# A change to a kernel

A Trainium2 kernel in raw Bass. Each change is traced through the code before it is run; then its result is given, and at the end why.

## The kernel

This version passes the check below. Parts that the changes do not touch are left out, as marked.

~~~python
import concourse.bass as bass
from concourse import mybir
from contextlib import ExitStack
def flamingo_gated_layer(
    nc: bass.Bass,
    x: bass.AP,
    ctx_img: bass.AP,
    g_xattn: bass.AP,
    g_ffn: bass.AP,
    Wq: bass.AP,
    bq: bass.AP,
    Wk: bass.AP,
# ... lines 13 to 23 left out
):
    fp32, f32r = mybir.dt.float32, mybir.dt.float32r
    i32, u32 = mybir.dt.int32, mybir.dt.uint32
# ... lines 27 to 29 left out
    P = 128
    B, S, D = x.shape
    LKV, DI = ctx_img.shape[1], ctx_img.shape[2]
    H = 16
    DK = D // H
    SCALE = float(DK) ** -0.5
    E, F2, _ = w12.shape
    F = F2 // 2
    TOPK = 2
    T = B * S
    CAP = -(-T * TOPK * 5 // (4 * E))
    EPS = 1e-5
    CLAMP = 10000.0
    KD = D // P
    KI = DI // P
    HG = H // KD
    TB = 2 * P
    NB = T // TB
    NBB = NB // B
    NT = CAP // P
    SB = 2 * P
    NSB = CAP // SB
    FC = 2 * P
    NCH = F // FC
    NU12 = 2 * FC // P
    NU3 = FC // P
# ... lines 56 to 62 stand in the diff
    with ExitStack() as whole:
        def sem(name):
            return whole.enter_context(nc.semaphore(name))
        stepped = {name: sem(f"stepped_{name}") for name in ("pool", "dve", "sp")}
        def wait_apart(eng, name, semaphore, value):
# ... lines 68 to 73 stand in the diff
                return stage.enter_context(nc.sbuf_tensor(name, shape, dt))
            upper = sb("upper", [P, P])
            ones = sb("ones", [P, P])
            zeros = sb("zeros", [P, 2 * ROW])
            expert_id = sb("expert_id", [P, E])
            neg_half = sb("neg_half", [P, 2])
            tok_count = sb("tok_count", [P, 2])
# ... lines 81 to 83 left out
            bv_row = sb("bv_row", [1, D])
            gamma_b = sb("gamma_b", [P, D])
# ... lines 86 to 88 left out
            wq_hi, wq_lo = (sb(f"wq_{h}", [P, KD, D], f32r) for h in ("hi", "lo"))
            wo_hi, wo_lo = (sb(f"wo_{h}", [P, KD, D], f32r) for h in ("hi", "lo"))
            k_hi, k_lo = ([sb(f"k_{h}{b}", [P, KD, HG * LKV], f32r) for b in range(B)] for h in ("hi", "lo"))
            v_hi, v_lo = ([sb(f"v_{h}{b}", [P, H, P], f32r) for b in range(B)] for h in ("hi", "lo"))
            xin = sb("xin", [P, 2, D])
            xT_hi, xT_lo = (sb(f"xT_{h}", [P, KD, TB], f32r) for h in ("hi", "lo"))
            qT_hi, qT_lo = (sb(f"qT_{h}", [P, KD, TB], f32r) for h in ("hi", "lo"))
            probs = [sb(f"probs{a}", [P, H, LKV]) for a in range(2)]
            pT_hi, pT_lo = (sb(f"pT_{h}", [P, H, TB], f32r) for h in ("hi", "lo"))
            aT_hi, aT_lo = (sb(f"aT_{h}", [P, KD, TB], f32r) for h in ("hi", "lo"))
# ... lines 99 to 117 left out
            chosen = sb("chosen", [P, 2, E])
            before = sb("before", [P, 2, E])
# ... lines 120 to 124 left out
            prep_loaded = sem("prep_loaded")
            consts_ready, prep_pe, prep_act, prep_dve, prep_pool = (
                sem(n) for n in ("consts_ready", "prep_pe", "prep_act", "prep_dve", "prep_pool"))
            zero_filled = sem("zero_filled")
            xin_loaded, xres_loaded, x1_stored = sem("xin_loaded"), sem("xres_loaded"), sem("x1_stored")
            w_ready, w_free = ([sem(f"{n}{i}") for i in range(2)] for n in ("w_ready", "w_free"))
            s_ready, s_free = sem("s_ready"), sem("s_free")
            pt_ready, pt_free = sem("pt_ready"), sem("pt_free")
            xhi_ready, qhi_ready, ahi_ready, pthi_ready = (
                sem(n) for n in ("xhi_ready", "qhi_ready", "ahi_ready", "pthi_ready"))
            max_ready, rs_ready, pn_ready = sem("max_ready"), sem("rs_ready"), sem("pn_ready")
            stats1_ready, rstd1_ready, xn_ready = sem("stats1_ready"), sem("rstd1_ready"), sem("xn_ready")
# ... lines 137 to 142 stand in the diff
            def unit(n, kind):
                if isinstance(n, int) and n == 0:
                    return {X: 2, Q: 3}[kind]
                at = 7 * n - 3 + kind
                if isinstance(n, int) and n >= NB - 1:
                    at = 7 * (NB - 1) - 3 + 5 * (n - NB + 1) + [V, O, N, L, C].index(kind)
                return at
            def steps(eng, step):
                step(0, 0, 0)
                step(1, 0, 0)
                with eng.Fori(2, NBB) as n:
# ... lines 154 to 161 left out
            with nc.Block() as block:
                @block.sync
                def _(sp):
                    def prep(dst, src, **kw):
                        sp.dma_start(dst, src, **kw).then_inc(prep_loaded, 16)
# ... lines 167 to 187 left out
                    sp.wait_ge(prep_pe, 2)
# ... lines 189 to 359 left out
                def _(dve):
# ... lines 361 to 365 left out
                    def settle():
                        wait_apart(dve, "dve", dve_done, state["base"] + state["k"])
# ... lines 368 to 463 left out
                    def step(n, b_s, b_v):
# ... lines 465 to 542 left out
                        if prior:
                            dve.wait_ge(chosen_ready, n)
                            for a in range(2):
                                dve.wait_ge(w_ready[a], unit(n, C) + 1)
                                nc.vector.tensor_tensor(prod[:, a, :, :], onehot[:, a, :, :],
                                                        bank[6 + a][:, 0:E].unsqueeze(1).to_broadcast([P, TOPK, E]),
                                                        ALU.mult).then_inc(w_free[a], 1)
# ... lines 550 to 567 left out
                            nc.vector.tensor_tensor(slot[:, :, :], slotf[:, :, :], over[:, :, :], ALU.add)\
                              .then_inc(slot_ready, 1)
                            done(nc.vector.tensor_scalar(tok_count[:, :], tok_count[:, :], float(-TB), None, ALU.add))
                        if has(n, 2):
                            stats1(n + 2)
                    def counted(n, b_s, b_v):
                        if isinstance(n, int) and n == 0:
                            step(n, b_s, b_v)
                            state["after0"] = state["base"] + state["k"]
                            return
                        late = max(0, n - (NB - 2)) if isinstance(n, int) else 0
                        state["base"], state["k"] = state["after0"] + PER_STEP * (n - 1) - STATS1 * late, 0
# ... lines 580 to 585 stand in the diff
                        n, at = 3 * len(pairs), 0
                        for (s_hi, s_lo), (m_hi, m_lo) in pairs:
                            for st, mv in ((s_hi, m_hi), (s_hi, m_lo), (s_lo, m_hi)):
                                last = nc.tensor.matmul(out_ap, st, mv, start=(at == 0), stop=(at == n - 1))
                                at += 1
                        return last
                    pe.wait_ge(prep_loaded, 16 * N_PREP)
                    pe.wait_ge(consts_ready, 2)
                    for b in range(B):
                        for k in range(KI):
                            nc.tensor.transpose(bank[b][:, k * P:(k + 1) * P], row[:, b, k * P:(k + 1) * P], ident[:, :])
                    for k in range(KD):
                        a, c = divmod(k, KD // 2)
                        last = nc.tensor.transpose(bank[2][:, k * E:(k + 1) * E],
                                                   row[0:E, a, DI + c * P:DI + (c + 1) * P], ident[0:E, 0:E])
                    last.then_inc(prep_pe, 1)
                    pe.wait_ge(prep_dve, 1)
                    ctxT = xnT
                    for b in range(B):
# ... lines 605 to 610 left out
                        last = nc.tensor.matmul(bank[6 + b][:, :], ones[0:1, :], bv_row[:, :], start=False, stop=True)
                    last.then_inc(prep_pe, 1)
                    pe.wait_ge(prep_dve, 3)
                    def transposes_x(blk, at):
                        pe.wait_ge(xn_ready, 2 * blk + 2)
                        for i in range(2):
                            if at is not None:
                                pe.wait_ge(w_free[i], at)
                            for kk in range(2):
                                for a in range(2):
                                    last = nc.tensor.transpose(bank[6 + i][:, kk * TB + a * P:kk * TB + (a + 1) * P],
                                                               xin[:, a, (2 * i + kk) * P:(2 * i + kk + 1) * P], ident[:, :])
                            last.then_inc(w_ready[i], 1)
                    def queries(blk, at):
                        pe.wait_ge(w_free[0], at)
                        pe.wait_ge(w_free[1], at)
                        for m in range(KD):
# ... lines 628 to 631 left out
                            if m % 2:
                                last.then_inc(w_ready[i], 1)
# ... lines 634 to 650 left out
                    def step(n, b_s, b_v):
# ... lines 652 to 657 left out
                        if prior:
                            pe.wait_ge(pt_free, 8 * n)
                            for i in range(2):
# ... lines 661 to 666 left out
                                last.then_inc(w_ready[i], 1)
# ... lines 668 to 684 left out
                        if prior:
                            for a in range(2):
                                pe.wait_ge(row_ready, 2 * (n - 1) + a + 1)
                                pe.wait_ge(w_free[a], unit(n, N))
                                for k in range(KD):
                                    last = nc.tensor.transpose(bank[6 + a][:, k * P:(k + 1) * P],
                                                               row[:, a, k * P:(k + 1) * P], ident[:, :])
                                last.then_inc(w_ready[a], 1)
                            for a in range(2):
                                pe.wait_ge(w_free[a], unit(n, L))
                                for k in range(KD):
                                    last = nc.tensor.matmul(bank[6 + a][:, 0:E], xnT[:, a, k, :], rwT[:, k, :],
                                                            start=(k == 0), stop=(k == KD - 1))
                                last.then_inc(w_ready[a], 1)
                        if has(n, 0):
                            probs_T(n, 1)
                        if prior:
                            pe.wait_ge(chosen_ready, n)
                            for a in range(2):
                                pe.wait_ge(w_free[a], unit(n, C))
                                nc.tensor.matmul(bank[6 + a][:, 0:E], upper[:, :], chosen[:, a, :], start=True, stop=False)
# ... lines 706 to 711 stand in the diff
            raw12 = [sb(f"raw12_{i}", [P, NU12, D]) for i in range(2)]
# ... lines 713 to 769 stand in the diff
                    def load_weights(e, c, par):
                        src12 = w12.rearrange("e (h c r p) d -> h e c p r d", h=2, c=NCH, p=P)
                        for half in range(2):
                            sp.dma_start(raw12[par][:, half * NU3:(half + 1) * NU3, :],
                                         src12[half, bass.ds(e, 1), c, :, :, :].rearrange("e p r d -> (e p) r d"))\
                              .then_inc(raw12_loaded[par], 16)
                        src3 = w3.rearrange("e (k p) (c f) -> e c p k f", p=P, f=FC)[bass.ds(e, 1), c, :, :, :]
                        sp.dma_start(raw3[par][:, :, :], src3.rearrange("e p k f -> (e p) k f"))\
                          .then_inc(raw3_loaded[par], 16)
                    load_weights(0, 0, 0)
# ... lines 780 to 923 stand in the diff
                        n, at = 3 * len(pairs), 0
                        for (s_hi, s_lo), (m_hi, m_lo) in pairs:
                            for st, mv in ((s_hi, m_hi), (s_hi, m_lo), (s_lo, m_hi)):
# ... lines 927 to 1012 stand in the diff
_OUTS = [((2, 2048, 512), 'float32')]
def kernel(**inputs):
    import numpy as _np
    import concourse.bacc as _bacc
    from concourse import mybir as _mybir
    from concourse.bass_utils import run_bass_kernel_spmd as _run
    nc = _bacc.Bacc("TRN2", target_bir_lowering=False, num_devices=1)
    arrays, args = {}, []
    for name in _INS:
        a = _np.ascontiguousarray(inputs[name])
        arrays[f"in_{name}_dram"] = a
        args.append(nc.dram_tensor(f"in_{name}_dram", a.shape, _mybir.dt.from_np(a.dtype), kind="ExternalInput").ap())
    for i, (shape, dtype) in enumerate(_OUTS):
        dt = _mybir.dt.from_np(_np.dtype(dtype))
        args.append(nc.dram_tensor(f"out_{i}_dram", shape, dt, kind="ExternalOutput").ap())
# ... lines 1028 to 1030 left out
~~~

## The check

Each version is built for the chip and then run in the instruction-level simulator with its race detector on. The run must end, and the outputs must be finite and agree with the reference within bounds. A version can fail by a data race, a semaphore race, a deadlock, NaN or inf, wrong values, a read of memory that it has not written, or a refusal by the build. The simulator fills memory that was never written with NaN and refuses most reads of bytes that still belong to an earlier tile.

## Change 1, to the kernel above

~~~diff
--- before.py
+++ after.py
@@ -56,7 +56,6 @@
     NU = NU12 + NU3
     ROW = D + 8
     C_TOK, C_W0, C_W1, C_IDX = D, D + 1, D + 2, D + 3
-    XR = 5
     x_tok = x.rearrange("b s d -> (b s) d")
     out_tok = out.rearrange("b s d -> (b s) d")
     xbuf = nc.dram_tensor("expert_rows", [E * CAP, ROW], fp32, kind="Internal").ap()
@@ -68,6 +67,7 @@
             eng.wait_ge(semaphore, value)
             eng.sem_inc(stepped[name], 1)
         ident = whole.enter_context(nc.sbuf_tensor("ident", [P, P], fp32))
+        counts = whole.enter_context(nc.sbuf_tensor("counts", [1, E], i32))
         bank = [whole.enter_context(nc.psum_tensor(f"bank{i}", [P, 512], fp32)) for i in range(8)]
         with ExitStack() as stage:
             def sb(name, shape, dt=fp32):
@@ -137,6 +137,7 @@
             stats2_ready, rstd2_ready, row_ready = sem("stats2_ready"), sem("rstd2_ready"), sem("row_ready")
             xb_ready, gap_ready, e1_ready = sem("xb_ready"), sem("gap_ready"), sem("e1_ready")
             chosen_ready, slot_ready, scattered = sem("chosen_ready"), sem("slot_ready"), sem("scattered")
+            sums_ready, counts_ready = sem("sums_ready"), sem("counts_ready")
             dve_done, pool_done = sem("dve_done"), sem("pool_done")
             N_PREP = 14
             V, X, O, Q, N, L, C = range(7)
@@ -580,6 +581,10 @@
                         step(n, b_s, b_v)
                         assert state["k"] == PER_STEP - (0 if has(n, 2) else STATS1), state["k"]
                     steps(dve, counted)
+                    settle()
+                    nc.vector.tensor_copy(chosen[:, 0, :], before[:, 0, :]).then_inc(sums_ready, 1)
+                    dve.wait_ge(counts_ready, 1)
+                    nc.vector.tensor_copy(counts[:, :], bank[0][0:1, 0:E])
                 @block.tensor
                 def _(pe):
                     def passes(out_ap, pairs):
@@ -706,6 +711,8 @@
                                 nc.tensor.matmul(bank[6 + a][:, 0:E], ones[:, :], before[:, a, :], start=False, stop=True)\
                                   .then_inc(w_ready[a], 1)
                     steps(pe, step)
+                    pe.wait_ge(sums_ready, 1)
+                    nc.tensor.matmul(bank[0][:, 0:E], ones[:, :], chosen[:, 0, :], start=True, stop=True).then_inc(counts_ready, 1)
         with ExitStack() as stage:
             def sb(name, shape, dt=fp32):
                 return stage.enter_context(nc.sbuf_tensor(name, shape, dt))
@@ -713,57 +720,82 @@
             raw3 = [sb(f"raw3_{i}", [P, KD, FC]) for i in range(2)]
             w12_hi, w12_lo = ([sb(f"w12_{h}{i}", [P, KD, NU12, P], f32r) for i in range(2)] for h in ("hi", "lo"))
             w3_hi, w3_lo = ([sb(f"w3_{h}{i}", [P, NU3, D], f32r) for i in range(2)] for h in ("hi", "lo"))
-            xrow = [sb(f"xrow{i}", [P, D]) for i in range(XR)]
+            xrow = sb("xrow", [P, NT, ROW])
             xT_hi, xT_lo = (sb(f"slotsT_{h}", [P, KD, CAP], f32r) for h in ("hi", "lo"))
             silu = [sb(f"silu{i}", [P, SB]) for i in range(2)]
             h32 = [sb(f"h32_{i}", [P, SB]) for i in range(2)]
-            h_hi, h_lo = ([sb(f"h_{h}{i}", [P, NU3, SB], f32r) for i in range(2)] for h in ("hi", "lo"))
+            h_hi, h_lo = ([sb(f"h_{h}{i}", [P, NU3, SB], f32r) for i in range(3)] for h in ("hi", "lo"))
             yacc = sb("yacc", [P, NT, D])
             yout = sb("yout", [P, NT, D])
-            meta = sb("meta", [P, NT, 4])
             first_is_e = sb("first_is_e", [P, NT])
             wdiff = sb("wdiff", [P, NT])
             wslot = sb("wslot", [P, NT])
             token = sb("token", [P, NT], i32)
             e_now = sb("e_now", [P, 1])
             raw12_loaded, raw3_loaded = ([sem(f"{n}_loaded{i}") for i in range(2)] for n in ("raw12", "raw3"))
-            xrow_loaded = [sem(f"xrow_loaded{i}") for i in range(XR)]
-            tp_ready = sem("tp_ready")
-            whi_ready, wlo_ready = sem("whi_ready"), sem("wlo_ready")
-            xThi_ready, xTlo_ready = sem("slotsT_hi_ready"), sem("slotsT_lo_ready")
+            xrow_loaded = sem("xrow_loaded")
+            tp_ready, hi_done, lo_done = sem("tp_ready"), sem("hi_done"), sem("lo_done")
             g_ready, u_ready = sem("g_ready"), sem("u_ready")
             silu_ready, h32_ready = sem("silu_ready"), sem("h32_ready")
             hhi_ready, hlo_ready = sem("hhi_ready"), sem("hlo_ready")
             y_ready, y_added = sem("y_ready"), sem("y_added")
             yout_ready, yout_free = sem("yout_ready"), sem("yout_free")
-            meta_loaded, weights_ready, added = sem("meta_loaded"), sem("weights_ready"), sem("added")
-            idx_done = sem("idx_done")
+            weights_ready, added, idx_done = sem("weights_ready"), sem("added"), sem("idx_done")
             GB, UB, YB, TBK = bank[0:2], bank[2:4], bank[4:6], bank[6:8]
             STEPS = NSB * NU3
+            BT = SB // P
             UNITS = NU * NCH + NT
-            ECH = E * NCH
-            def chunk_order(c):
-                order = []
-                for s in range(NSB):
-                    for j in range(NU3):
-                        order.append(("G1", s, j))
-                        if s == 0:
-                            order += [("U", 2 * j, 0), ("U", 2 * j + 1, 0)]
-                        if s == 1:
-                            order.append(("U", NU12 + j, 0))
-                    if c == NCH - 1:
-                        order += [("X", 2 * s, 0), ("X", 2 * s + 1, 0)]
-                    if s:
-                        order.append(("G2", s - 1, 0))
-                order.append(("G2", NSB - 1, 0))
-                return order
-            steps_before = lambda e, c: (e * NCH + c) * STEPS
-            tiles_before = lambda e, c: (e * NCH + c) * NT
-            def tp_at(e, c, u=None, t=None):
-                at = NU + NT + e * UNITS + c * NU
-                if t is None:
-                    return at + u + (2 if c == NCH - 1 and u >= NU12 else 0)
-                return at + t + (NU12 if t < 2 else NU)
+            hbuf = lambda s: 0 if s == 0 else 1 + s % 2
+            def blocks(eng, n_e, g1, g2, skip, end):
+                g1(0)
+                def level(s):
+                    def tail():
+                        if s < NSB:
+                            skip(s, NSB - s)
+                        g2(0, max(0, s - 2))
+                        if s > 1:
+                            g2(s - 1, s - 1)
+                        if s < NSB:
+                            end(s, NSB - s)
+                    if s == NSB:
+                        tail()
+                        return
+                    with eng.If(n_e > s * SB):
+                        g1(s)
+                        if s >= 2:
+                            g2(s - 1, s - 2)
+                        level(s + 1)
+                    with eng.Else():
+                        tail()
+                level(1)
+            def experts(eng, chunk):
+                with eng.Fori(0, E) as e:
+                    n_e = eng.value_load(counts[0:1, bass.ds(e, 1)], min_val=0, max_val=T)
+                    chunk(e, 0, 0, 0, n_e, True, False)
+                    with eng.Fori(0, NCH // 2 - 1) as pair:
+                        for i in (1, 2):
+                            chunk(e, pair * 2 + i, i % 2, pair + 1, n_e, False, False)
+                    chunk(e, NCH - 1, (NCH - 1) % 2, NCH // 2, n_e, False, True)
+            steps_before = lambda e, c: e * (NCH * STEPS) + c * STEPS
+            tiles_before = lambda e, c: e * (NCH * NT) + c * NT
+            units_ahead = NU + BT
+            def units_before(e, c, first):
+                return e * UNITS + units_ahead if first else e * UNITS + c * NU + (units_ahead + NT - BT)
+            def slots_at(t):
+                return NU12 + (t if t < BT else t - BT)
+            def w3_at(u, first, last):
+                return u + (NT - BT if first else BT if last else 0)
+            def units_of(s, j, first, last):
+                units = []
+                if s == 0:
+                    units += [("U", u, u) for u in (2 * j, 2 * j + 1)]
+                    if j == NU3 - 1 and (first or last):
+                        units += [("X", t, slots_at(t)) for t in (range(BT, 2 * BT) if first else range(BT))]
+                elif first and s < NSB - 1:
+                    t = BT * (s + 1) + j
+                    units.append(("X", t, slots_at(t)))
+                return units
+            ahead = [("U", u) for u in range(NU12)] + [("X", t) for t in range(BT)] + [("U", u) for u in range(NU12, NU)]
             with nc.Block() as block:
                 @block.sync
                 def _(sp):
@@ -780,144 +812,158 @@
                     load_weights(0, 1, 1)
                     with sp.Fori(0, E - 1) as e:
                         for c in range(NCH):
-                            sp.wait_ge(whi_ready, (e * NCH + c + 1) * NU)
+                            sp.wait_ge(tp_ready, units_before(e, c, c == 0))
                             load_weights(e + (c + 2) // NCH, (c + 2) % NCH, c % 2)
                     for c in range(NCH - 1):
-                        sp.wait_ge(whi_ready, ((E - 1) * NCH + c + 1) * NU)
+                        sp.wait_ge(tp_ready, units_before(E - 1, c, c == 0))
                         load_weights(E - 1 if c + 2 < NCH else 0, (c + 2) % NCH, c % 2)
                 @block.gpsimd
                 def _(pool):
-                    def load_slots(e, t):
-                        r = t % XR
-                        pool.dma_start(xrow[r][:, :], xbuf[bass.ds(e * CAP + t * P, P), 0:D]).then_inc(xrow_loaded[r], 16)
+                    def load_slots(e):
+                        pool.dma_start(xrow[:, :, :], xbuf[bass.ds(e * CAP, CAP), :].rearrange("(t p) c -> p t c", p=P))\
+                            .then_inc(xrow_loaded, 16)
                     nc.gpsimd.memset(e_now[:, :], 0.0).then_inc(idx_done, 1)
-                    pool.sem_inc(yout_free, NT)
-                    for t in range(NT):
-                        if t >= XR:
-                            wait_apart(pool, "pool", xTlo_ready, t - XR + 1)
-                        load_slots(0, t)
+                    pool.sem_inc(yout_free, 1)
+                    load_slots(0)
                     def expert(e, nxt):
-                        pool.dma_start(meta[:, :, :],
-                                       xbuf[bass.ds(e * CAP, CAP), D:D + 4].rearrange("(t p) c -> p t c", p=P))\
-                            .then_inc(meta_loaded, 16)
-                        wait_apart(pool, "pool", xTlo_ready, NT * (e + 1))
-                        for t in range(XR):
-                            load_slots(nxt, t)
-                        wait_apart(pool, "pool", meta_loaded, 16 * (e + 1))
+                        n_e = pool.value_load(counts[0:1, bass.ds(e, 1)], min_val=0, max_val=T)
+                        wait_apart(pool, "pool", xrow_loaded, 16 * (e + 1))
                         wait_apart(pool, "pool", idx_done, 3 * e + 1)
-                        nc.gpsimd.tensor_scalar(token[:, :], meta[:, :, 0], -1.0, float(T), ALU.mult, ALU.add)
-                        nc.gpsimd.tensor_scalar(first_is_e[:, :], meta[:, :, 3], e_now[:, 0:1], None, ALU.is_equal)
-                        nc.gpsimd.tensor_tensor(wdiff[:, :], meta[:, :, 1], meta[:, :, 2], ALU.subtract).then_inc(idx_done, 1)
+                        nc.gpsimd.tensor_scalar(token[:, :], xrow[:, :, C_TOK], -1.0, float(T), ALU.mult, ALU.add)
+                        nc.gpsimd.tensor_scalar(first_is_e[:, :], xrow[:, :, C_IDX], e_now[:, 0:1], None, ALU.is_equal)
+                        nc.gpsimd.tensor_tensor(wdiff[:, :], xrow[:, :, C_W0], xrow[:, :, C_W1], ALU.subtract)\
+                          .then_inc(idx_done, 1)
                         pool.wait_ge(idx_done, 3 * e + 2)
                         nc.gpsimd.tensor_tensor(wdiff[:, :], wdiff[:, :], first_is_e[:, :], ALU.mult).then_inc(idx_done, 1)
                         pool.wait_ge(idx_done, 3 * e + 3)
-                        nc.gpsimd.tensor_tensor(wslot[:, :], wdiff[:, :], meta[:, :, 2], ALU.add).then_inc(weights_ready, 1)
+                        nc.gpsimd.tensor_tensor(wslot[:, :], wdiff[:, :], xrow[:, :, C_W1], ALU.add).then_inc(weights_ready, 1)
                         nc.gpsimd.tensor_scalar_add(e_now[:, :], e_now[:, :], 1.0).then_inc(idx_done, 1)
-                        for t in range(NT):
-                            if t < XR:
-                                wait_apart(pool, "pool", xTlo_ready, NT * (e + 1) + t + 1)
-                                load_slots(nxt, t + XR)
+                        wait_apart(pool, "pool", tp_ready, units_before(e, 0, True) + NU12 + NT - BT)
                         wait_apart(pool, "pool", idx_done, 3 * e + 4)
-                        for t in range(NT):
-                            wait_apart(pool, "pool", yout_ready, NT * (e + 1) + t + 1)
+                        load_slots(nxt)
+                        def add_rows(t, rows):
                             nc.gpsimd.indirect_dma_start(
                                 out=out_tok, out_offset=bass.IndirectOffsetOnAxis(ap=token[:, t:t + 1], axis=0),
-                                in_=yout[:, t, :], in_offset=None, bounds_check=T - 1, oob_is_err=False,
+                                in_=yout[:, rows, :], in_offset=None, bounds_check=T - 1, oob_is_err=False,
                                 compute_op=ALU.add).then_inc(added, 16)
+                        def scatter(s, place):
+                            for tt in range(BT):
+                                wait_apart(pool, "pool", yout_ready, NT * (e + 1) + BT * place + tt + 1)
+                                add_rows(BT * s + tt, BT * s + tt)
+                        def end(s, left):
+                            pool.sem_inc(yout_ready, BT * left)
+                            for t in range(BT * s, NT):
+                                add_rows(t, 0)
+                        blocks(pool, n_e, lambda s: None, scatter, lambda s, left: None, end)
                         wait_apart(pool, "pool", added, 16 * NT * (e + 1))
-                        pool.sem_inc(yout_free, NT)
+                        pool.sem_inc(yout_free, 1)
                     with pool.Fori(0, E - 1) as e:
                         expert(e, e + 1)
                     expert(E - 1, 0)
                 @block.scalar
                 def _(act):
-                    def w_hi(par, u, at):
+                    def hi_half(kind, i, par, at):
                         act.wait_ge(tp_ready, at + 1)
-                        if u < NU12:
-                            dst, src = w12_hi[par][:, :, u, :], TBK[u % 2][:, :].rearrange("p (k f) -> p k f", k=KD)
+                        src = TBK[i % 2][:, :]
+                        if kind == "X":
+                            dst, src = xT_hi[:, :, i * P:(i + 1) * P], src.rearrange("p (k t) -> p k t", k=KD)
+                        elif i < NU12:
+                            dst, src = w12_hi[par][:, :, i, :], src.rearrange("p (k f) -> p k f", k=KD)
                         else:
-                            dst, src = w3_hi[par][:, u - NU12, :], TBK[u % 2][:, :]
-                        nc.scalar.copy(dst, src).then_inc(whi_ready, 1)
-                    def slots_hi(t, at):
-                        act.wait_ge(tp_ready, at + 1)
-                        nc.scalar.copy(xT_hi[:, :, t * P:(t + 1) * P], TBK[t % 2][:, :].rearrange("p (k t) -> p k t", k=KD))\
-                          .then_inc(xThi_ready, 1)
+                            dst = w3_hi[par][:, i - NU12, :]
+                        nc.scalar.copy(dst, src).then_inc(hi_done, 1)
                     act.sem_inc(yout_ready, NT)
-                    for u in range(NU):
-                        w_hi(0, u, u)
-                    for t in range(NT):
-                        slots_hi(t, NU + t)
-                    with act.Fori(0, E) as e:
-                        for c in range(NCH):
-                            for what, i, j in chunk_order(c):
-                                q = i * NU3 + j
-                                if what == "G1":
-                                    at = steps_before(e, c) + q
-                                    act.wait_ge(g_ready, at + 1)
-                                    if c or q >= 2:
-                                        act.wait_ge(h32_ready, at - 1)
-                                    nc.scalar.activation(silu[q % 2][:, :], GB[q % 2][:, 0:SB], ACT.Silu).then_inc(silu_ready, 1)
-                                    act.wait_ge(h32_ready, at + 1)
-                                    nc.scalar.copy(h_hi[i % 2][:, j, :], h32[q % 2][:, :]).then_inc(hhi_ready, 1)
-                                elif what == "U":
-                                    w_hi((c + 1) % 2, i, tp_at(e, c, u=i))
-                                elif what == "X":
-                                    slots_hi(i, tp_at(e, c, t=i))
-                                elif c == NCH - 1:
-                                    if i == 0:
-                                        act.wait_ge(weights_ready, e + 1)
-                                        act.wait_ge(yout_free, NT * (e + 1))
-                                    for t in (2 * i, 2 * i + 1):
-                                        act.wait_ge(y_added, tiles_before(e, c) + t + 3)
-                                        nc.scalar.activation(yout[:, t, :], yacc[:, t, :], ACT.Copy,
-                                                             scale=wslot[:, t:t + 1]).then_inc(yout_ready, 1)
+                    for at, (kind, i) in enumerate(ahead):
+                        hi_half(kind, i, 0, at)
+                    def chunk(e, c, par, half, n_e, first, last):
+                        units = units_before(e, c, first)
+                        def g1(s):
+                            for j in range(NU3):
+                                q = s * NU3 + j
+                                at = steps_before(e, c) + q
+                                act.wait_ge(g_ready, at + 1)
+                                nc.scalar.activation(silu[q % 2][:, :], GB[q % 2][:, 0:SB], ACT.Silu).then_inc(silu_ready, 1)
+                                act.wait_ge(h32_ready, at + 1)
+                                nc.scalar.copy(h_hi[hbuf(s)][:, j, :], h32[q % 2][:, :]).then_inc(hhi_ready, 1)
+                                for kind, i, place in units_of(s, j, first, last):
+                                    hi_half(kind, i, 1 - par, units + place)
+                        def g2(s, place):
+                            if last:
+                                if place == 0:
+                                    act.wait_ge(weights_ready, e + 1)
+                                    act.wait_ge(yout_free, e + 1)
+                                for tt in range(BT):
+                                    t = BT * s + tt
+                                    act.wait_ge(y_added, tiles_before(e, c) + BT * place + tt + 3)
+                                    nc.scalar.activation(yout[:, t, :], yacc[:, t, :], ACT.Copy,
+                                                         scale=wslot[:, t:t + 1]).then_inc(yout_ready, 1)
+                        def skip(s, left):
+                            act.sem_inc(g_ready, NU3 * left)
+                            act.sem_inc(h32_ready, NU3 * left)
+                            if first and left > 1:
+                                act.sem_inc(tp_ready, BT * (left - 1))
+                        blocks(act, n_e, g1, g2, skip, lambda s, left: None)
+                        for u in range(NU12, NU):
+                            hi_half("U", u, 1 - par, units + w3_at(u, first, last))
+                    experts(act, chunk)
                 @block.vector
                 def _(dve):
-                    def w_lo(par, u, count):
-                        dve.wait_ge(whi_ready, count)
-                        if u < NU12:
-                            dst, src = w12_lo[par][:, :, u, :], TBK[u % 2][:, :].rearrange("p (k f) -> p k f", k=KD)
-                            hi = w12_hi[par][:, :, u, :]
+                    def lo_half(kind, i, par, at):
+                        dve.wait_ge(hi_done, at + 1)
+                        src = TBK[i % 2][:, :]
+                        if kind == "X":
+                            cols = slice(i * P, (i + 1) * P)
+                            dst, hi, src = xT_lo[:, :, cols], xT_hi[:, :, cols], src.rearrange("p (k t) -> p k t", k=KD)
+                        elif i < NU12:
+                            dst, hi, src = w12_lo[par][:, :, i, :], w12_hi[par][:, :, i, :], src.rearrange("p (k f) -> p k f", k=KD)
                         else:
-                            dst, src, hi = w3_lo[par][:, u - NU12, :], TBK[u % 2][:, :], w3_hi[par][:, u - NU12, :]
-                        nc.vector.tensor_tensor(dst, src, hi.bitcast(fp32), ALU.subtract).then_inc(wlo_ready, 1)
-                    def slots_lo(t, count):
-                        dve.wait_ge(xThi_ready, count)
-                        cols = slice(t * P, (t + 1) * P)
-                        nc.vector.tensor_tensor(xT_lo[:, :, cols], TBK[t % 2][:, :].rearrange("p (k t) -> p k t", k=KD),
-                                                xT_hi[:, :, cols].bitcast(fp32), ALU.subtract).then_inc(xTlo_ready, 1)
-                    dve.sem_inc(y_added, 2)
-                    for u in range(NU):
-                        w_lo(0, u, u + 1)
-                    for t in range(NT):
-                        slots_lo(t, t + 1)
-                    with dve.Fori(0, E) as e:
-                        for c in range(NCH):
-                            for what, i, j in chunk_order(c):
-                                q = i * NU3 + j
-                                if what == "G1":
-                                    at = steps_before(e, c) + q
-                                    dve.wait_ge(u_ready, at + 1)
-                                    dve.wait_ge(silu_ready, at + 1)
-                                    nc.vector.tensor_tensor(h32[q % 2][:, :], silu[q % 2][:, :], UB[q % 2][:, 0:SB], ALU.mult)\
-                                      .then_inc(h32_ready, 1)
-                                    dve.wait_ge(hhi_ready, at + 1)
-                                    nc.vector.tensor_tensor(h_lo[i % 2][:, j, :], h32[q % 2][:, :],
-                                                            h_hi[i % 2][:, j, :].bitcast(fp32), ALU.subtract).then_inc(hlo_ready, 1)
-                                elif what == "U":
-                                    w_lo((c + 1) % 2, i, (e * NCH + c + 1) * NU + i + 1)
-                                elif what == "X":
-                                    slots_lo(i, NT * (e + 1) + i + 1)
+                            dst, hi = w3_lo[par][:, i - NU12, :], w3_hi[par][:, i - NU12, :]
+                        nc.vector.tensor_tensor(dst, src, hi.bitcast(fp32), ALU.subtract).then_inc(lo_done, 1)
+                    dve.sem_inc(y_added, BT)
+                    for at, (kind, i) in enumerate(ahead):
+                        lo_half(kind, i, 0, at)
+                    def chunk(e, c, par, half, n_e, first, last):
+                        units = units_before(e, c, first)
+                        def g1(s):
+                            for j in range(NU3):
+                                q = s * NU3 + j
+                                at = steps_before(e, c) + q
+                                dve.wait_ge(u_ready, at + 1)
+                                dve.wait_ge(silu_ready, at + 1)
+                                nc.vector.tensor_tensor(h32[q % 2][:, :], silu[q % 2][:, :], UB[q % 2][:, 0:SB], ALU.mult)\
+                                  .then_inc(h32_ready, 1)
+                                dve.wait_ge(hhi_ready, at + 1)
+                                nc.vector.tensor_tensor(h_lo[hbuf(s)][:, j, :], h32[q % 2][:, :],
+                                                        h_hi[hbuf(s)][:, j, :].bitcast(fp32), ALU.subtract).then_inc(hlo_ready, 1)
+                                for kind, i, place in units_of(s, j, first, last):
+                                    lo_half(kind, i, 1 - par, units + place)
+                        def g2(s, place):
+                            for tt in range(BT):
+                                t = BT * s + tt
+                                dve.wait_ge(y_ready, tiles_before(e, c) + BT * place + tt + 1)
+                                if first:
+                                    dve.wait_ge(yout_ready, NT * (e + 1))
+                                    nc.vector.tensor_copy(yacc[:, t, :], YB[tt][:, :]).then_inc(y_added, 1)
                                 else:
-                                    for t in (2 * i, 2 * i + 1):
-                                        dve.wait_ge(y_ready, tiles_before(e, c) + t + 1)
-                                        if c == 0:
-                                            dve.wait_ge(yout_ready, NT * e + t + 1)
-                                            nc.vector.tensor_copy(yacc[:, t, :], YB[t % 2][:, :]).then_inc(y_added, 1)
-                                        else:
-                                            dve.wait_ge(y_added, tiles_before(e, c) + t + 3 - NT)
-                                            nc.vector.tensor_tensor(yacc[:, t, :], YB[t % 2][:, :], yacc[:, t, :], ALU.add)\
-                                              .then_inc(y_added, 1)
+                                    dve.wait_ge(y_added, tiles_before(e, c) + BT)
+                                    nc.vector.tensor_tensor(yacc[:, t, :], YB[tt][:, :], yacc[:, t, :], ALU.add)\
+                                      .then_inc(y_added, 1)
+                        def skip(s, left):
+                            dve.sem_inc(u_ready, NU3 * left)
+                            dve.sem_inc(silu_ready, NU3 * left)
+                            dve.sem_inc(hhi_ready, NU3 * left)
+                            if first and left > 1:
+                                dve.sem_inc(hi_done, BT * (left - 1))
+                                dve.wait_ge(lo_done, units + NU12 + BT * s)
+                                dve.sem_inc(lo_done, BT * (left - 1))
+                        def end(s, left):
+                            dve.sem_inc(y_ready, BT * left)
+                            dve.wait_ge(y_added, tiles_before(e, c) + BT + BT * s)
+                            dve.sem_inc(y_added, BT * left)
+                        blocks(dve, n_e, g1, g2, skip, end)
+                        for u in range(NU12, NU):
+                            lo_half("U", u, 1 - par, units + w3_at(u, first, last))
+                    experts(dve, chunk)
                 @block.tensor
                 def _(pe):
                     def passes(out_ap, pairs):
@@ -927,86 +973,66 @@
                                 last = nc.tensor.matmul(out_ap, st, mv, start=(at == 0), stop=(at == n - 1))
                                 at += 1
                         return last
-                    def weight_unit(par, u):
+                    def transpose_unit(kind, i, par, at):
+                        if not isinstance(at, int) or at >= 2:
+                            pe.wait_ge(lo_done, at - 1)
                         for k in range(KD):
-                            src = raw12[par][:, u, k * P:(k + 1) * P] if u < NU12 else \
-                                raw3[par][:, k, (u - NU12) * P:(u - NU12 + 1) * P]
-                            last = nc.tensor.transpose(TBK[u % 2][:, k * P:(k + 1) * P], src, ident[:, :])
-                        last.then_inc(tp_ready, 1)
-                    def slot_unit(t):
-                        for k in range(KD):
-                            last = nc.tensor.transpose(TBK[t % 2][:, k * P:(k + 1) * P],
-                                                       xrow[t % XR][:, k * P:(k + 1) * P], ident[:, :])
+                            if kind == "X":
+                                src = xrow[:, i, k * P:(k + 1) * P]
+                            elif i < NU12:
+                                src = raw12[par][:, i, k * P:(k + 1) * P]
+                            else:
+                                src = raw3[par][:, k, (i - NU12) * P:(i - NU12 + 1) * P]
+                            last = nc.tensor.transpose(TBK[i % 2][:, k * P:(k + 1) * P], src, ident[:, :])
                         last.then_inc(tp_ready, 1)
                     pe.wait_ge(raw12_loaded[0], 32)
                     pe.wait_ge(raw3_loaded[0], 16)
-                    for u in range(NU):
-                        if u >= 2:
-                            pe.wait_ge(wlo_ready, u - 1)
-                        weight_unit(0, u)
-                    for t in range(NT):
-                        if t < 2:
-                            pe.wait_ge(wlo_ready, NU - 1 + t)
-                        else:
-                            pe.wait_ge(xTlo_ready, t - 1)
-                        pe.wait_ge(xrow_loaded[t % XR], 16 * (t // XR + 1))
-                        slot_unit(t)
-                    with pe.Fori(0, E) as e:
-                        for c in range(NCH):
-                            par = c % 2
-                            order = chunk_order(c)
-                            units = [w for w in order if w[0] in "UX"]
-                            for what, i, j in order:
-                                q = i * NU3 + j
-                                if what == "G1":
-                                    at = steps_before(e, c) + q
-                                    if q == 0:
-                                        pe.wait_ge(wlo_ready, (e * NCH + c) * NU + NU12)
-                                    if c == 0 and j == 0:
-                                        pe.wait_ge(xTlo_ready, NT * e + 2 * i + 2)
-                                    slots = slice(i * SB, (i + 1) * SB)
-                                    moving = [(xT_hi[:, k, slots], xT_lo[:, k, slots]) for k in range(KD)]
-                                    stat = lambda r: [(w12_hi[par][:, k, r, :], w12_lo[par][:, k, r, :]) for k in range(KD)]
-                                    if c or q >= 2:
-                                        pe.wait_ge(silu_ready, at - 1)
-                                    passes(GB[q % 2][:, 0:SB], list(zip(stat(j), moving))).then_inc(g_ready, 1)
-                                    if c or q >= 2:
-                                        pe.wait_ge(h32_ready, at - 1)
-                                    passes(UB[q % 2][:, 0:SB], list(zip(stat(NU3 + j), moving))).then_inc(u_ready, 1)
-                                elif what in "UX":
-                                    n = units.index((what, i, j))
-                                    if n >= 2:
-                                        k0, i0, _ = units[n - 2]
-                                    elif c:
-                                        k0, i0 = "U", n - 2
-                                    else:
-                                        k0, i0 = None, None
-                                    if k0 == "U":
-                                        pe.wait_ge(wlo_ready, (e * NCH + c + 1) * NU + i0 + 1)
-                                    elif k0 == "X":
-                                        pe.wait_ge(xTlo_ready, NT * (e + 1) + i0 + 1)
-                                    else:
-                                        pe.wait_ge(xTlo_ready, NT * (e + 1) - 1 + n)
-                                    if what == "U":
-                                        if i == 0:
-                                            pe.wait_ge(raw12_loaded[(c + 1) % 2], 32 * (e * (NCH // 2) + (c + 1) // 2 + 1))
-                                        if i == NU12:
-                                            pe.wait_ge(raw3_loaded[(c + 1) % 2], 16 * (e * (NCH // 2) + (c + 1) // 2 + 1))
-                                        weight_unit((c + 1) % 2, i)
-                                    else:
-                                        pe.wait_ge(xrow_loaded[i % XR], 16 * ((e + 1) * (NT // XR) + i // XR + 1))
-                                        slot_unit(i)
-                                else:
-                                    pe.wait_ge(hlo_ready, steps_before(e, c) + (i + 1) * NU3)
-                                    if i == 0:
-                                        pe.wait_ge(wlo_ready, (e * NCH + c + 1) * NU)
-                                    for tt in range(2):
-                                        t = 2 * i + tt
-                                        pe.wait_ge(y_added, tiles_before(e, c) + t + 1)
-                                        cols = slice(tt * P, (tt + 1) * P)
-                                        passes(YB[tt][:, :], [((h_hi[i % 2][:, f, cols], h_lo[i % 2][:, f, cols]),
-                                                               (w3_hi[par][:, f, :], w3_lo[par][:, f, :]))
-                                                              for f in range(NU3)]).then_inc(y_ready, 1)
+                    pe.wait_ge(xrow_loaded, 16)
+                    for at, (kind, i) in enumerate(ahead):
+                        transpose_unit(kind, i, 0, at)
+                    def chunk(e, c, par, half, n_e, first, last):
+                        units = units_before(e, c, first)
+                        loads = e * (NCH // 2) + half + 1
+                        def g1(s):
+                            stat = lambda r: [(w12_hi[par][:, k, r, :], w12_lo[par][:, k, r, :]) for k in range(KD)]
+                            slots = slice(s * SB, (s + 1) * SB)
+                            moving = [(xT_hi[:, k, slots], xT_lo[:, k, slots]) for k in range(KD)]
+                            if s == 0:
+                                pe.wait_ge(lo_done, units - NU3)
+                            elif first:
+                                pe.wait_ge(lo_done, units + slots_at(BT * s + BT - 1) + 1)
+                            for j in range(NU3):
+                                q = s * NU3 + j
+                                at = steps_before(e, c) + q
+                                if not first or q >= 2:
+                                    pe.wait_ge(silu_ready, at - 1)
+                                passes(GB[q % 2][:, 0:SB], list(zip(stat(j), moving))).then_inc(g_ready, 1)
+                                if not first or q >= 2:
+                                    pe.wait_ge(h32_ready, at - 1)
+                                passes(UB[q % 2][:, 0:SB], list(zip(stat(NU3 + j), moving))).then_inc(u_ready, 1)
+                                for kind, i, place in units_of(s, j, first, last):
+                                    if kind == "U" and i == 0:
+                                        pe.wait_ge(raw12_loaded[1 - par], 32 * loads)
+                                    if kind == "X" and i == 0:
+                                        pe.wait_ge(xrow_loaded, 16 * (e + 2))
+                                    transpose_unit(kind, i, 1 - par, units + place)
+                        def g2(s, place):
+                            pe.wait_ge(hlo_ready, steps_before(e, c) + (s + 1) * NU3)
+                            if place == 0:
+                                pe.wait_ge(lo_done, units)
+                            for tt in range(BT):
+                                pe.wait_ge(y_added, tiles_before(e, c) + BT * place + tt + 1)
+                                cols = slice(tt * P, (tt + 1) * P)
+                                passes(YB[tt][:, :], [((h_hi[hbuf(s)][:, f, cols], h_lo[hbuf(s)][:, f, cols]),
+                                                       (w3_hi[par][:, f, :], w3_lo[par][:, f, :]))
+                                                      for f in range(NU3)]).then_inc(y_ready, 1)
+                        def end(s, left):
+                            pe.sem_inc(hlo_ready, NU3 * left)
+                        blocks(pe, n_e, g1, g2, lambda s, left: None, end)
+                        pe.wait_ge(raw3_loaded[1 - par], 16 * loads)
+                        for u in range(NU12, NU):
+                            transpose_unit("U", u, 1 - par, units + w3_at(u, first, last))
+                    experts(pe, chunk)
 _INS = ['x', 'ctx_512', 'g_xattn', 'g_ffn', 'L0_xattn_Wq', 'L0_xattn_bq', 'L0_xattn_Wk', 'L0_xattn_bk', 'L0_xattn_Wv',
         'L0_xattn_bv', 'L0_xattn_Wo', 'L0_xattn_bo', 'L0_ffn_ln_gamma', 'L0_ffn_ln_beta', 'L0_ffn_router_w',
         'L0_ffn_w12', 'L0_ffn_w3']
~~~

### Trace

1. The diff in order.
 - `XR` goes; `counts` [1,E] i32 is added in the outer stack.
 - New semaphores `sums_ready` and `counts_ready`.
 - DVE tail: `before`→`chosen`, then `bank[0]`→`counts`. PE tail: one matmul into `bank[0]`.
 - Stage 2: `xrow` becomes one [P,NT,ROW] tile, `meta` goes, and h gets 3 buffers.
 - `hi_done`/`lo_done` replace four semaphores. `blocks` adds data-dependent If/Else, with `sem_inc` standing in for skipped work.
 - SP waits move to `tp_ready`. Pool, ACT, DVE and PE are rewritten, the last three around `chunk`.

2. Sizes. T = 2·2048 = 4096 and D = 512, so KD = 4, NU12 = 4, NU3 = 2, NU = 6 and BT = 2. E is not printed; the old code's `NT // XR` with XR = 5 fits E = 8: CAP = 1280, NT = 10, NSB = 5. Stage 2 bytes per partition: raw 24576, w12 32768, w3 16384, xrow 20800, xT 40960, silu and h32 4096, h 12288, yacc and yout 40960. The total is near 193 KiB·1000 bytes, that is about 193 000, under roughly 212 900. It fits for that E.

3. Tail of block 1. Does `chosen` get overwritten while PE reads it? DVE waited `w_ready[a]` at `unit(n, C) + 1` for both a, which follows the matmuls on `upper` and `before`; closed. PE waits `sums_ready` before reading. The new matmul is fp32 SBUF to PSUM with start=True, and DVE waits `counts_ready` before a [1,E] read; integers up to 4096 are exact. The last writer of `before[:, 0, :]`, and whether it covers the last block, is in left-out lines; nothing is concluded. The `counts` copy carries no semaphore, so its visibility to `value_load` rests on the end of the first Block, which already separates reused SBUF and banks; its mechanism is not printed.

4. Transpose positions. `ahead` is U0-3, X0-1, U4-5: positions 0..7, `units_ahead` = 8. First chunk, e = 0: units = 8; U0-3 at +0..3, X2,X3 at +4,+5, then for s = 1..3, X4..X9 at +6..+11, and U4,U5 at +12,+13. The sum is 22, and `units_before(0,1,False)` = 6+8+8 = 22. The last chunk uses 8, reaching (e+1)·UNITS+8. Every position alternates `TBK[i % 2]`, and `lo_done >= at - 1` frees the bank two positions back. This agrees.

5. Skipped positions. At skip(s), X through block s has run, leaving BT·(left−1). For s = 1, left = 4: 6 positions, +6..+11. ACT adds 6 to `tp_ready`, DVE adds 6 to `hi_done` and, after `lo_done >= units+6`, 6 to `lo_done`. U4 at +12 then waits `lo_done >= units+11`, which is met. For s = 4, left = 1, nothing is added and all have run.

6. Can one wait on `tp_ready` be met by the wrong increments? Pool waits units+12 before `load_slots(nxt)`. For s = 3, real X units give +10; either ACT's 2 or PE's U4,U5 reach +12. In both cases PE has finished its last X transpose, since matmuls complete in issue order, as the Trainium skill's TensorE page states. The data is safe; a strict detector could still dislike it, but only for n_e in (512,768], while an even routing gives 1024. SP's wait for c = 1 needs 22, the exact sum; position +14 needs `lo_done >= units+13`, hence ACT past its skip. Closed.

7. Step counters. PE's next chunk waits `silu_ready >= sb-1`. DVE's skip adds 2·left ≥ 2 after waiting for every real silu, so the threshold cannot be reached without it. `h32_ready` has the mirror form on ACT. `g_ready`, `u_ready`, `hhi_ready` and `y_ready` are waited on only by the engine that adds the stand-in; `hlo_ready` is waited on only by PE, which adds in `end`. ACT lost its wait on `h32_ready` before writing silu; the previous trip waits `h32_ready >= at+1`, which covers `silu[q % 2]` from two steps earlier.

8. g2 order and places. Tail s = 1: g2(0,0). s = 3: g2(1,0), g2(0,1), g2(2,2). Full: g2(1,0), (2,1), (3,2), (0,3), (4,4). Places are contiguous, so `y_added` with its seed of 2 frees `YB[tt]` correctly. hbuf maps 0,1,2,3,4 to 0,2,1,2,1. Does g1(3) overwrite block 1's h? PE issues g2(1) before g1(3), and ACT waits `g_ready`, DVE `u_ready`, of that step; closed. `end` waits `y_added >= tiles+2+2s` and then adds 2·left: total tiles+12, equal to the next base plus 2.

9. Weight loads. c = 0: loads = e·NCH/2+1 for raw[1]. Middle, c = 1 and 2: half = 1, giving +2 for raw[0] and raw[1]. Last: half = NCH/2, raw[0] of the next expert. SP reloads raw[c%2] only after `units_before(e,c,…)`, where chunk c's U4,U5 are counted. Matches.

10. Pool. `xrow_loaded` counts 16·(e+1); PE's X0 for the next expert waits 16·(e+2), reached through `load_slots(nxt)`, whose tp wait depends only on the first chunk; no cycle. Does that load race with the `xrow` reads for `wslot`? `idx_done >= 3e+4` is the later `e_now` add, and each core finishes its `wslot` share before it. `end` scatters `yout[:, 0, :]`, written at an already awaited place, under tokens of unfilled slots. Whether those are T depends on the zero fill, whose lines are left out; `C_TOK` of 0 gives T, beyond bounds_check T−1.

11. `yout_ready`. DVE's first chunk waits NT·(e+1); ACT's 2s plus pool's 2·left make NT, and pool adds only after its own waits. `yout_free` now steps by 1 against `e + 1`. Consistent.

12. Weighing. The riskiest new access is the reload of `xrow` under a mixed `tp_ready`, closed by `units_before(e, 0, True) + NU12 + NT - BT` together with PE order. The remaining doubt is the writer of `before`, the unmarked `counts` copy and nested `Else`, none of which the printed lines decide against it. The forecast is that it passes.

Verdict before the run: it passes the check (chance of passing: 66 in 100).

### Result

The version failed with a semaphore race.

~~~text
SemaphoreRace: PE (I-7260) increments semaphore 149:tp_ready from 369 to 370 and is not ordered after Pool (I-4466)'s wait for it >= 368, which can be met by Activation (I-5132) (incremented it to 368) and also by this update: on hardware the wait may pass after either.
~~~

## Trying a fix

Step 6 found this: Pool's wait for 368 on `tp_ready` is units+12 with e = 6 (356+12). After `skip(3, 2)`, Activation's two stand-ins reach it, or PE's U4 and U5, whose last update is the 369-to-370 one. The wait must count all fourteen.

~~~diff
--- before.py
+++ after.py
@@ -839,5 +839,5 @@
                         nc.gpsimd.tensor_tensor(wslot[:, :], wdiff[:, :], xrow[:, :, C_W1], ALU.add).then_inc(weights_ready, 1)
                         nc.gpsimd.tensor_scalar_add(e_now[:, :], e_now[:, :], 1.0).then_inc(idx_done, 1)
-                        wait_apart(pool, "pool", tp_ready, units_before(e, 0, True) + NU12 + NT - BT)
+                        wait_apart(pool, "pool", tp_ready, units_before(e, 1, False))
                         wait_apart(pool, "pool", idx_done, 3 * e + 4)
                         load_slots(nxt)
~~~

The count becomes units+14, which needs every PE update and every stand-in of chunk 0. PE's next update waits `lo_done` for U4, hence Activation past its skip, so it is ordered. SP already uses this value. U4 and U5 need no Pool load, so no cycle appears. A second fault in experts 6 or 7, hidden so far, is the main risk. Chance of passing: 82 in 100.

The patched version passed the check.

The run confirms that moving Pool's wait to units+14 removes the race; the patched version was not run on a chip. The patch removes the fault but orders more than the data needs: the reload can no longer overlap what PE still does in chunk 0 after its last X transpose, U4 and U5 included. "The wait must count all fourteen" is too wide: by the printed code a wait for units+12 on `lo_done`, which DVE alone raises, would also do. The value e = 6 rests on sizes that are not printed; the real units and Activation's stand-in also sum to units+12 after `skip(1, 4)` and `skip(2, 3)`, so an increment to 368 alone does not tell the three apart, but only after `skip(3, 2)` can U4 and U5 meet the wait without that stand-in, as the message says of the update to 370.

## Why change 1 failed

The rule is the check's: an increment that a wait did not count is safe when ordered after the wait or after the increments it counted. Before the change Pool waited on `xTlo_ready`, which only DVE raised.

The chip would likely be unharmed here: ACT's skip follows its copies of every real X, and U4 and U5 follow those copies too, so the `xrow` reads precede the reload either way.

The trace in hindsight. Step 6 reached the exact wait and both incrementers, then closed it with "The data is safe; a strict detector could still dislike it". The check lists a semaphore race as a failure by itself, so safe data could not close it.

Its "only for n_e in (512,768]" is right by the count. With n_e at or below 512, Activation's stand-in also brings the count to units+12, but U4 and U5 cannot reach it without that stand-in. But the step leaned on "an even routing gives 1024", an assumption about inputs. ACT's increment in the message shows that a skip with a stand-in ran. The printed code showed enough: `act.sem_inc(tp_ready, ...)` beside PE's `last.then_inc(tp_ready, 1)`, an outside waiter on Pool, and U5's `pe.wait_ge(lo_done, at - 1)`, which DVE's stand-in satisfies without ACT's skip. The wait of SP for c = 1, which the same step checked, counts the full chunk; the patched version gives Pool that same count.

Step 12 called the same access closed by the threshold "together with PE order", which answers the data question only. Step 2's "193 KiB·1000 bytes" is a muddled unit; the listed terms sum to 192832 bytes.

To carry over. When skipped work is replaced by `sem_inc` from a second engine, check for each wait on that semaphore that every increment it does not count is ordered after the wait or after the increments it counts, or cannot meet the wait in place of one it counts; safety of the guarded data does not settle the semaphore check.
